# A change to a kernel

A Trainium2 kernel in raw Bass. Each change is traced through the code before it is run; then its result is given, and at the end why.

## The inputs

From the reference program:

~~~python
kernel_name = 'mk_decoder_postln_d2_seqx_r2_1117a1'
~~~

The reference program's inputs, by name, type and shape:

~~~text
x: float32 [8, 100, 512]
ctx_1024: float32 [8, 722, 512]
mask_BxS2_ik0: int32 [8, 722]
L0_attn_lmlg: float32 [512]
L0_attn_theta: float32 [512]
L0_attn_last_conv_init: float32 [512]
L0_xattn_Wq: float32 [512, 512]
L0_xattn_bq: float32 [512]
L0_xattn_Wk: float32 [512, 512]
L0_xattn_bk: float32 [512]
L0_xattn_Wv: float32 [512, 512]
L0_xattn_bv: float32 [512]
L0_xattn_Wo: float32 [512, 512]
L0_xattn_bo: float32 [512]
L0_ffn_U1: float32 [512, 128]
L0_ffn_V1: float32 [128, 2048]
L0_ffn_b1: float32 [2048]
L0_ffn_U2: float32 [2048, 128]
L0_ffn_V2: float32 [128, 512]
L0_ffn_b2: float32 [512]
L1_attn_Wq: float32 [512, 512]
L1_attn_Wk: float32 [512, 512]
L1_attn_Wv: float32 [512, 512]
L1_attn_Wo: float32 [512, 512]
L1_attn_gn_weight: float32 [512]
L1_attn_gn_bias: float32 [512]
L1_xattn_Wq: float32 [512, 512]
L1_xattn_Wkv: float32 [512, 1024]
L1_xattn_Wproj: float32 [512, 512]
L1_xattn_bproj: float32 [512]
L1_ffn_w1_w: float32 [2048, 512]
L1_ffn_w1_s: float32 [2048]
L1_ffn_w2_w: float32 [2048, 512]
L1_ffn_w2_s: float32 [2048]
L1_ffn_h1_w: float32 [2048, 2048]
L1_ffn_h1_s: float32 [2048]
L1_ffn_h2_w: float32 [2048, 2048]
L1_ffn_h2_s: float32 [2048]
L1_ffn_w3_w: float32 [512, 2048]
L1_ffn_w3_s: float32 [512]
~~~

## The kernel

This version passes the check below. Parts that the changes do not touch are left out, as marked.

~~~python
import concourse.bass as bass
from concourse import mybir
from contextlib import ExitStack
from collections import namedtuple
NB, T, D = 8, 100, 512
KEYS = 722
H, HD = 16, 32
P = 128
C = D // P
TOK = NB * T
HALF = TOK // 2
G = H // C
FF = 2048
M = FF // P
# ... lines 15 to 33 left out
COL_AT = {}
# ... lines 35 to 37 left out
LN_CONV, LN_ATT0, LN_FFN0, LN_RET, LN_ATT1, LN_FFN1 = (NB * i for i in range(6))
# ... lines 39 to 55 left out
FFN_PAIRS = M // 2 + 2 * M + 2 * C
# ... lines 57 to 61 left out
def decoder_kernel(nc, d):
# ... lines 63 to 77 left out
    with ctx:
# ... lines 79 to 81 left out
        x_res = at("x_res", [T, NB, D], fp32)
# ... lines 83 to 87 left out
        mv = at("mv", [T, 2, 2], fp32)
        veps = at("veps", [T, 2, 1], fp32)
        rstd = at("rstd", [T, 2, 1], fp32)
# ... lines 91 to 141 left out
        assert top[0] <= shared_end + 2 * 4 * C * TOK
        parts = (rinv, lows, oraw)
        top[0] = conv_at
        cin = at("cin", [P, C, TOK], fp32)
# ... lines 146 to 150 left out
        acc = at("acc", [P, C, TOK], fp32)
# ... lines 152 to 156 left out
        f_p, f_q = pair("f_p", [P, TOK]), pair("f_q", [P, TOK])
# ... lines 158 to 162 left out
        qk = [at("q_rope", [P, C, TOK], fp32), at("k_rope", [P, C, TOK], fp32)]
# ... lines 164 to 190 left out
        h_act = at("h_act", [P, M, TOK], fp32)
        hid = pair("hid", [P, M, TOK])
        fw = pair("fw", [P, 2, BLK])
        silu, gated = at("silu", [P, 2, HALF], fp32), at("gated", [P, 2, HALF], fp32)
        q_dram = nc.dram_tensor("q_parts", (2, P, C, TOK), fp32, kind="Internal").ap()
# ... lines 196 to 203 left out
        ln_bank = [psO[:, :], psJ[:, :]]
        bank4 = [t[:, i:i + KA] for i in (0, KA) for t in psS]
        conv_bank = [psO[:, :], psJ[:, :], psT[:, 0:KA], psT[:, KA:2 * KA]]
        def tx_at(n):
            if n // NB == LN_CONV // NB:
# ... lines 209 to 229 left out
        ln_eps, ln_rstd, ln_x = sem("ln_eps"), sem("ln_rstd"), sem("ln_x")
# ... lines 231 to 234 left out
        def sems(prefix, names):
            return namedtuple("Sems", names)(*[sem(prefix + n) for n in names.split()])
        A = sems("att_", "ctx_in0 ctx_in1 more_in late_a late_b ctx_hi ctx_even ctx_odd half_hi half_lo k_mm k_hi k_lo kd_out0 kd_out1 ks_in0 ks_in1 ks_in2 ks_in3 v_mm v_hi v_lo "
                         "q_mm q_hi q_lo q_out0 q_out1 qs_in0 qs_in1 qs_in2 qs_in3 s_mm maxed nm_hi nm t_mm rows_set st_mm exped pt_hi lo_even lo_odd pv_mm "
                         "u_done sums r_done z_done x_done o_sum o_scaled o_biased o_hi o_lo resid_done mask_in mask_done shift "
                         "mask_out pads")
        F = sems("ffn0_", "p_mm p_hi p_lo h_mm h_act h_hi h_lo acc_mm q_hi q_lo")
# ... lines 242 to 248 stand in the diff
                return
            eng.wait_ge(s, v)
        def wait_apart(eng, s, v):
            wait(eng, s, v)
            if not isinstance(v, int):
                eng.sem_inc(apart, 1)
        def block_parts(name, i, w):
# ... lines 256 to 259 left out
            if len(w.hi.shape) == 2:
                sl = slice(wide * i, wide * (i + 1))
                return w.hi[:, sl], w.lo[:, sl], src
            k = wide // w.hi.shape[-1]
            sl = slice(k * i, k * (i + 1))
# ... lines 265 to 287 left out
        def _(sp):
# ... lines 289 to 329 left out
            def queries_out(L, us):
                for u in us:
                    h, m = divmod(u, C)
# ... lines 333 to 461 left out
            for b in range(NB):
                sp.wait_ge(ln_x, LN_LAST + b + 1)
                sp.dma_start(d["out"][b], x_res[:, b, :]).then_inc(out_done, 16)
            sp.wait_ge(out_done, 16 * NB)
        @block.gpsimd
        def _(pool):
            def split_lo(name, i, w):
# ... lines 469 to 471 left out
                nc.gpsimd.tensor_tensor(lo, src, hi, ALU.subtract).then_inc(w_split, 1)
# ... lines 473 to 476 left out
            def half_lo(n, c, i):
                wait_apart(pool, A.half_hi, 8 * n + 4 * i + c + 1)
                src, hi, lo = half_part(c, i)
                nc.gpsimd.tensor_tensor(lo, src, hi, ALU.subtract).then_inc(A.half_lo, 1)
            def odd_probs_lo(L, b, t):
                h = 2 * t + 1
                wait_apart(pool, A.pt_hi, H * (b + NB * L) + h + 1)
                nc.gpsimd.tensor_tensor(pT[:, h % 4, :, T:2 * T], p[:, t % 2, :].rearrange("p (k t) -> p k t", k=NKC),
                                        pT[:, h % 4, :, 0:T], ALU.subtract).then_inc(A.lo_odd, 1)
# ... lines 486 to 500 left out
            def root(n, s):
                wait_apart(pool, ln_mv, n + 1)
                nc.gpsimd.tensor_scalar(veps[:, s, :], mv[:, s, 1:2], EPS, None, ALU.add).then_inc(ln_eps, 1)
                wait_apart(pool, ln_eps, n + 1)
                nc.gpsimd.tensor_tensor(rstd[:, s, :], veps[:, s, :], mhalf[0:T, 0:1], ALU.pow).then_inc(ln_rstd, 1)
            def shift(L, b):
                n = (LN_ATT0, LN_ATT1)[L] + b
                wait_apart(pool, ln_rstd, n + 1)
                nc.gpsimd.tensor_scalar(veps[:, 0, :], mv[:, 0, 0:1], rstd[:, 0, :], -1.0, ALU.mult, ALU.mult)\
                  .then_inc(A.shift, 1)
            def add_bias(L, b, n, done):
                if not (isinstance(n, int) and n == NB):
                    wait_apart(pool, ln_y, n - NB)
                nc.gpsimd.tensor_tensor(resid[:, 0, :], x_res[:, b, :], rows[:, :], ALU.add).then_inc(done, 1)
# ... lines 515 to 544 left out
            for b in range(NB):
                root(LN_CONV + b, b % 2)
            pool.wait_ge(conv_done, C * (NB + 1))
            pool.wait_ge(ln_rstd, LN_CONV + NB)
# ... lines 549 to 558 left out
            root(LN_ATT0 + NB - 1, 0)
            def second_bias(bs):
                for b in bs:
                    wait_apart(pool, tx_mm, LN_ATT0 + b + 1)
                    nc.gpsimd.tensor_tensor(x_res[:, b, :], x_res[:, b, :], rows[:, :], ALU.add).then_inc(ffn0_resid, 1)
            pool.wait_ge(ln_x, LN_ATT0 + NB)
# ... lines 565 to 573 left out
            for b in range(NB // 2):
                root(LN_FFN0 + b, b % 2)
# ... lines 576 to 581 left out
            for u in range(R_UNITS):
                if u < NB // 2:
                    root(LN_FFN0 + NB // 2 + u, u % 2)
# ... lines 585 to 592 left out
                nc.gpsimd.tensor_tensor(cosx[:, u % 2, :].rearrange("p (b t) -> p b t", t=T),
                                        qk[w][:, m, h * HALF:(h + 1) * HALF]
                                        .rearrange("p (b t) -> p b t", t=T),
                                        ctab[:, :].unsqueeze(1).to_broadcast([P, NB // 2, T]), ALU.mult)\
# ... lines 597 to 602 left out
            def keys_lo(b):
                wait_apart(pool, R.kb_hi, b + 1)
                nc.gpsimd.tensor_tensor(kb.lo[:, :, :], qk[1][:, :, bass.ds(b * T, T)], kb.hi[:, :, :], ALU.subtract)\
                  .then_inc(R.k_ready, 1)
            def retention_pool(b, prev=True, before=True, after=True):
                if prev:
                    wait_apart(pool, R.g_dev, b)
                    nc.gpsimd.tensor_tensor(gsq[:, :], gd[:, :], gd[:, :], ALU.mult).then_inc(R.g_sq, 1)
                    wait_apart(pool, R.g_sum2, b)
                    nc.gpsimd.tensor_scalar(geps[:, :], gsum2[:, :], 1.0 / HD, EPS, ALU.mult, ALU.add)\
# ... lines 613 to 615 left out
                if before:
                    root(LN_RET + b - 2, 0)
# ... lines 618 to 622 left out
            with nc.gpsimd.Fori(2, NB - 1) as b:
# ... lines 624 to 639 left out
            def ffn_lo(i, es=range(2)):
                for e in es:
                    wait_apart(pool, w_hi, 2 * i + (BLOCKS["w12"] + e + 1))
                    nc.gpsimd.tensor_tensor(fw.lo[:, e, :], raw[:, e, :], fw.hi[:, e, :], ALU.subtract)\
                      .then_inc(w_split, 1)
            ffn_lo(0, (0,))
            pool.wait_ge(w_split, BLOCKS["w12"] + 1)
# ... lines 647 to 656 stand in the diff
                act.wait_ge(tx_mm, n + 1)
                nc.scalar.activation(xT.hi[:, :, b * T:(b + 1) * T],
                                     tx_at(n).rearrange("p (c t) -> p c t", c=C), ACT.Copy)\
                  .then_inc(tx_hi, 1)
            def weights_hi(name, i, w):
                n = BLOCKS[name] + i
                hi, _, src = block_parts(name, i, w)
                act.wait_ge(raw_in[n % 2], 16 * (n // 2 + 1))
                nc.scalar.activation(hi, src, ACT.Copy).then_inc(w_hi, 1)
            def context_hi(L, c):
# ... lines 667 to 670 left out
                nc.scalar.activation(cT.hi[:, c, :], context_part(c), ACT.Copy).then_inc(A.ctx_hi, 1)
            def half_hi(L, b, c, i):
# ... lines 673 to 680 left out
                nc.scalar.activation(hi, src, ACT.Copy).then_inc(A.half_hi, 1)
            def query_hi(L, u):
# ... lines 683 to 687 left out
                if L == 0:
                    nc.scalar.activation(dst, src, ACT.Identity, bias=col("bq", u % C)).then_inc(A.q_hi, 1)
                else:
                    nc.scalar.activation(dst, src, ACT.Copy).then_inc(A.q_hi, 1)
            def keys_hi(L, b, g, i):
# ... lines 693 to 697 left out
                if L == 0:
                    nc.scalar.activation(dst, psJ[:, 0:kn], ACT.Identity, bias=col("bk", g)).then_inc(A.k_hi, 1)
                else:
                    nc.scalar.activation(dst, psJ[:, 0:kn], ACT.Copy).then_inc(A.k_hi, 1)
            def values_hi(L, b, j):
# ... lines 703 to 707 left out
                nc.scalar.activation(values_at(vv, n, j, 0),
                                     v_bank[j][0:n, 0:D].rearrange("p (r e c) -> p r e c", e=2, c=HD), ACT.Copy)\
                  .then_inc(A.v_hi, 1)
            def attention(L):
                def even_probs(b, t):
# ... lines 713 to 715 left out
                    nc.scalar.activation(pT[:, h % 4, :, 0:T].rearrange("p (i k) t -> p i k t", i=2),
                                         st_view[0].rearrange("p i (k t) -> p i k t", k=HK), ACT.Exp, scale=SCALE)\
                      .then_inc(A.pt_hi, 1)
                    nc.scalar.activation(st_view[0], st_view[0], ACT.Exp, scale=SCALE).then_inc(A.exped, 1)
                def odd_probs(b, t):
# ... lines 721 to 723 left out
                    nc.scalar.activation(p[:, t % 2, :].rearrange("p (i n) -> p i n", i=2), st_view[1],
                                         ACT.Exp, scale=SCALE)
                    nc.scalar.activation(pT[:, h % 4, :, 0:T].rearrange("p (i k) t -> p i k t", i=2),
                                         st_view[1].rearrange("p i (k t) -> p i k t", k=HK), ACT.Exp, scale=SCALE)\
                      .then_inc(A.pt_hi, 1)
                def norm_apply(b):
                    act.wait_ge(A.shift, b + (NB - 1) * L + 1)
                    nc.scalar.activation(x_res[:, b, :], y[:, 0, :], ACT.Identity, bias=veps[:, 0, :],
                                         scale=rstd[:, 0, :]).then_inc(ln_x, 1)
                def max_rows(b, t):
                    act.wait_ge(A.t_mm, PAIRS * (b + NB * L) + t + 1)
                    nc.scalar.activation(qS[STACK:TROWS, 2 * t:2 * t + 2, :],
                                         psS[0][0:3, KEYS:KEYS + 2 * T].rearrange("p (e t) -> p e t", e=2), ACT.Copy)\
                      .then_inc(A.rows_set, 1)
                def sums(b, rinv=rinv):
# ... lines 739 to 741 left out
                    for j in range(G):
                        r = 2 * HD * (1 - j % 2)
                        cp = nc.scalar.activation(rinv[HD * j:HD * (j + 1), :, :], heads_sum[r:r + HD, j:H:G, :], ACT.Copy)
                    cp.then_inc(A.sums, 1)
                def high_values(b, oraw=oraw):
                    for j in range(G):
                        r = HD * (j % 2)
                        cp = nc.scalar.activation(oraw[HD * j:HD * (j + 1), :, :], heads_sum[r:r + HD, j:H:G, :], ACT.Copy)
                    cp.then_inc(A.z_done, 1)
                def output_hi(b, oraw=oraw):
                    act.wait_ge(A.o_biased if L == 0 else A.o_scaled, b + 1 + (NB if L else 0))
                    nc.scalar.activation(oT.hi[:, :, :], oraw[:, :, :], ACT.Copy).then_inc(A.o_hi, 1)
                def batch(b, last, first=False):
                    for t in range(PAIRS):
# ... lines 756 to 775 left out
                        if t == 6 and not first:
                            norm_apply(b - 1)
# ... lines 778 to 798 left out
                with nc.scalar.Fori(1, NB - 1) as b:
# ... lines 800 to 807 left out
            nc.scalar.activation(dec[:, :, :], dec[:, :, :], ACT.Exp, scale=-1.0).then_inc(act_chain, 1)
# ... lines 809 to 815 left out
            for i in range(2):
                keys_hi(0, 0, 0, i)
            for i in range(2):
                weights_hi("wq0", i, wqo)
            for j in range(4):
                values_hi(0, 0, j)
            values_hi(0, 0, 4)
# ... lines 823 to 835 stand in the diff
            act.wait_ge(A.q_mm, 2 * C)
            for i in range(2):
                weights_hi("wo0", i, wqo)
            act.wait_ge(A.pads, 5)
            sums, high_values, output_hi = attention(0)
            for b in range(4):
                transposed_hi(LN_ATT0 + b, b)
            def ffn0_in_hi(h):
                act.wait_ge(F.p_mm, h + 1)
                nc.scalar.activation(f_p.hi[:, h * HALF:(h + 1) * HALF], p_bank[h][:, 0:HALF], ACT.Copy)\
# ... lines 846 to 853 left out
            def ffn0_out_hi(h):
                act.wait_ge(F.acc_mm, M * (h + 1))
                nc.scalar.activation(f_q.hi[:, h * HALF:(h + 1) * HALF], bank4[2 * h][:, 0:HALF], ACT.Copy)\
                  .then_inc(F.q_hi, 1)
            for u in range(2 * M):
                src = h_bank[u % 4][:, 0:HALF]
                act.wait_ge(F.h_mm, u + 1)
                if u % 2 or u > M + 4:
                    wait(act, F.acc_mm, u - 3)
                    nc.scalar.activation(f_g.hi[:, u % 4, :], src, ACT.Gelu_apprx_tanh, bias=col("b1", u % M))
                nc.scalar.activation(src, src, ACT.Gelu_apprx_tanh, bias=col("b1", u % M)).then_inc(F.h_act, 1)
# ... lines 865 to 883 left out
            for u in range(R_UNITS):
                h, w, m = u // (2 * C), u // C % 2, u % C
                act.wait_ge(R.q_mm, u + 1)
                nc.scalar.activation(qk[w][:, m, h * HALF:(h + 1) * HALF], bank4[u % 2][:, 0:HALF],
                                     ACT.Copy).then_inc(R.q_raw, 1)
                if 4 <= u < NB:
                    transposed_hi(LN_FFN0 + u, u)
            def values_in(b):
                ts = bass.ds(b * T, T)
                wait_apart(act, R.v_mm, b)
                nc.scalar.activation(xb.hi[:, :, :], xT.hi[:, :, ts], ACT.Copy)
                nc.scalar.activation(xb.lo[:, :, :], xT.lo[:, :, ts], ACT.Copy).then_inc(R.x_ready, 1)
            def queries_part_hi(b):
                wait_apart(act, R.q_ready, 32 * G * b)
                nc.scalar.activation(qs.hi[:, :, :], qk[0][:, :, bass.ds(b * T, T)], ACT.Copy).then_inc(R.q_hi, 1)
            def operands_hi(b):
                ts = bass.ds(b * T, T)
                wait_apart(act, R.s_mm, C * b)
                nc.scalar.activation(kb.hi[:, :, :], qk[1][:, :, ts], ACT.Copy).then_inc(R.kb_hi, 1)
            def probs_hi(b, g):
                act.wait_ge(R.decayed, C * b + g + 1)
                wait(act, R.pv_mm, C * b + g - 1)
                nc.scalar.activation(pb.hi[:, g % 2, :], p_raw[:, g % 2, :], ACT.Copy).then_inc(R.p_hi, 1)
            def ffn_hi(i, e):
                act.wait_ge(raw_in[e], 16 * i + 16 * (BLOCKS["w12"] // 2 + 1))
                nc.scalar.activation(fw.hi[:, e, :], raw[:, e, :], ACT.Copy).then_inc(w_hi, 1)
            def retention_values_hi(b):
                act.wait_ge(R.v_mm, b + 1)
                wait(act, R.pv_mm, C * b)
                nc.scalar.activation(vb.hi[:, :], psT[0:T, 0:D], ACT.Copy).then_inc(R.v_hi, 1)
            def retention_act(b, cur=True, prev=True, after=True, ahead=True):
# ... lines 915 to 922 left out
                if prev:
                    act.wait_ge(R.to_mm, b)
                    wait(act, R.o_lo, b - 1)
                    for c in range(C):
                        last = nc.scalar.activation(r_o[:, c, :], psJ[:, c * T:(c + 1) * T], ACT.Identity,
                                                    bias=col("gnb", c), scale=col("gnw", c))
                    last.then_inc(R.o_affine, 1)
                    act.wait_ge(R.o_affine, b)
                    nc.scalar.activation(r_oT.hi[:, :, :], r_o[:, :, :], ACT.Copy).then_inc(R.o_hi, 1)
# ... lines 932 to 947 left out
            with nc.scalar.Fori(2, NB - 2) as b:
# ... lines 949 to 987 left out
            def silu_unit(i, q, e):
                act.wait_ge(E.w_mm, 4 * i + q + 1)
                wait_apart(act, E.gated, 4 * i + (q - 1))
                nc.scalar.activation(silu[:, q % 2, :], bank4[q][:, 0:HALF], ACT.Silu,
                                     scale=cols[:, bass.ds(2 * i + (COL_AT["w1s"] + e), 1)])\
                  .then_inc(E.silu, 1)
# ... lines 994 to 998 left out
            silu_unit(0, 0, 0)
            silu_unit(0, 1, 1)
            transposed_hi(LN_ATT1 + NB - 1, NB - 1)
            silu_unit(0, 2, 0)
            ffn_hi(1, 0)
            silu_unit(0, 3, 1)
            ffn_hi(1, 1)
# ... lines 1006 to 1014 stand in the diff
                        act.wait_ge(E.blk_used, 2 * i + (M * stage + o + 1))
                        ffn_hi(pair, 0)
                        if last and o == 1:
                            act.wait_ge(E.act, 2 * M * (stage + 1) - 2)
                            convert(range(M // 2))
                        for h in range(2):
                            wait_apart(act, E.m_mm, 4 * i + (2 * M * stage + 2 * o + h + 1))
                            if stage:
                                act.wait_ge(E.conv_lo, M * stage)
                            nc.scalar.activation(h_act[:, 2 * i + o, h * HALF:(h + 1) * HALF],
                                                 bank4[2 * o + h][:, 0:HALF], ACT.Gelu,
                                                 scale=cols[:, bass.ds(2 * i + (COL_AT[name] + o), 1)])\
                              .then_inc(E.act, 1)
                        ffn_hi(pair, 1)
                with nc.scalar.Fori(0, M // 2 - 1) as i:
# ... lines 1030 to 1036 stand in the diff
                    act.wait_ge(E.blk_used, 2 * M + u + 1)
                    ffn_hi(M // 2 + 2 * M + u + 1, 0)
                wait_apart(act, E.m_mm, 4 * M + u + 1)
                if u == 0:
                    act.wait_ge(E.conv_lo, 2 * M)
                nc.scalar.activation(h_act[:, o, h * HALF:(h + 1) * HALF], bank4[2 * h + o % 2][:, 0:HALF], ACT.Copy,
# ... lines 1043 to 1048 stand in the diff
            def chain(ins):
                link[0] += 1
                ins.then_inc(dve_chain, 1)
                dve.wait_ge(dve_chain, link[0])
            def norm_stats(n, s, src):
                nc.vector.bn_stats(stats[:, s, :], src).then_inc(ln_stat, 1)
                wait_apart(dve, ln_stat, n + 1)
                nc.vector.bn_aggr(mv[:, s, :], stats[:, s, :]).then_inc(ln_mv, 1)
            def norm_apply(n, s, src, b):
                dve.wait_ge(ln_rstd, n + 1)
                nc.vector.tensor_scalar(x_res[:, b, :], src,
                                        mv[:, s, 0:1], rstd[:, s, :], ALU.subtract, ALU.mult).then_inc(ln_x, 1)
            def transposed_lo(n, b):
                dve.wait_ge(tx_hi, n + 1)
                sl = slice(b * T, (b + 1) * T)
                nc.vector.tensor_tensor(xT.lo[:, :, sl],
                                        tx_at(n).rearrange("p (c t) -> p c t", c=C),
                                        xT.hi[:, :, sl], ALU.subtract).then_inc(tx_lo, 1)
            def keys_lo(L, b, g, i):
# ... lines 1068 to 1070 left out
                if L == 0:
                    nc.vector.scalar_tensor_tensor(lo, psJ[:, 0:kn], col("bk", g), hi, ALU.add, ALU.subtract)\
                      .then_inc(A.k_lo, 1)
                else:
                    nc.vector.tensor_tensor(lo, psJ[:, 0:kn], hi, ALU.subtract).then_inc(A.k_lo, 1)
            def query_lo(L, u):
                dve.wait_ge(A.q_hi, 2 * C * L + u + 1)
                hi, lo, src = qst[:, u % 2, 0, :], qst[:, u % 2, 1, :], q_bank[u % 2][:, 0:HALF]
                if L == 0:
                    nc.vector.scalar_tensor_tensor(lo, src, col("bq", u % C), hi, ALU.add, ALU.subtract)\
                      .then_inc(A.q_lo, 1)
                else:
                    nc.vector.tensor_tensor(lo, src, hi, ALU.subtract).then_inc(A.q_lo, 1)
            def values_lo(L, b, j):
                dve.wait_ge(A.v_hi, NKC * (b + NB * L) + j + 1)
                n = key_rows(j)
                nc.vector.tensor_tensor(values_at(vv, n, j, 1),
                                        v_bank[j][0:n, 0:D].rearrange("p (r e c) -> p r e c", e=2, c=HD),
                                        values_at(vv, n, j, 0), ALU.subtract).then_inc(A.v_lo, 1)
            def context_lo(L, c):
                dve.wait_ge(A.ctx_hi, 4 * L + c + 1)
                nc.vector.tensor_tensor(cT.lo[:, c, :], context_part(c), cT.hi[:, c, :], ALU.subtract)\
                  .then_inc((A.ctx_even, A.ctx_odd)[c % 2], 1)
            def attention(L, base):
# ... lines 1095 to 1098 left out
                def low_parts(b, h):
                    dve.wait_ge(A.exped, PAIRS * (b + NB * L) + h // 2 + 1)
                    nc.vector.tensor_tensor(pT[:, h % 4, :, T:2 * T].rearrange("p (i k) t -> p i k t", i=2),
                                            st_view[h % 2].rearrange("p i (k t) -> p i k t", k=HK),
                                            pT[:, h % 4, :, 0:T].rearrange("p (i k) t -> p i k t", i=2), ALU.subtract)\
                      .then_inc((A.lo_even, A.lo_odd)[h % 2], 1)
                def max_parts(b, t):
# ... lines 1106 to 1109 left out
                    nc.vector.tensor_tensor(nmx[:, :, 2], nraw, nmx[:, :, 1], ALU.subtract).then_inc(A.nm, 1)
# ... lines 1111 to 1118 left out
                def outputs(b, parts=parts):
# ... lines 1120 to 1126 left out
                    nc.vector.tensor_tensor(oraw[:, :, :], oraw[:, :, :], rinv[:, :, :], ALU.mult).then_inc(A.o_scaled, 1)
# ... lines 1128 to 1132 left out
                def output_lo(b, oraw=oraw):
                    dve.wait_ge(A.o_hi, b + NB * L + 1)
                    nc.vector.tensor_tensor(oT.lo[:, :, :], oraw[:, :, :], oT.hi[:, :, :], ALU.subtract)\
                      .then_inc(A.o_lo, 1)
                def add_residual(b):
                    dve.wait_ge(A.resid_done, b + NB * L + 1)
                    dve.wait_ge(ln_in, base + b + 1)
                    dve.wait_ge(ln_x, base + b)
# ... lines 1141 to 1182 left out
                with nc.vector.Fori(1, NB - 1) as b:
# ... lines 1184 to 1188 left out
            def reduce_angle(x, n):
                chain(nc.vector.tensor_scalar(n, x, 1.0 / 6.283185307179586, MAGIC, ALU.mult, ALU.add))
                chain(nc.vector.tensor_scalar(n, n, -MAGIC, None, ALU.add))
                for part in TWO_PI:
                    chain(nc.vector.scalar_tensor_tensor(x, n, -part, x, ALU.mult, ALU.add))
            def weights_lo(name, i, w):
# ... lines 1195 to 1197 left out
                nc.vector.tensor_tensor(lo, src, hi, ALU.subtract).then_inc(w_split, 1)
# ... lines 1199 to 1202 left out
            chain(nc.vector.tensor_tensor(dec[:, :, :], kvec[:, :, :],
                                          e1[:, :].unsqueeze(2).to_broadcast([P, C, TAPS]), ALU.mult))
            assert link[0] == CH_DEC
            chain(nc.vector.tensor_tensor(ang[:, :, :], kvec[:, :, :],
                                          th[:, :].unsqueeze(2).to_broadcast([P, C, TAPS]), ALU.mult))
            reduce_angle(ang[:, :, :], turns[:, :, :])
            chain(nc.vector.tensor_scalar(turns[:, :, :], ang[:, :, :], -1.0, None, ALU.mult))
            chain(nc.vector.tensor_tensor(ang[:, :, :], ang[:, :, :], turns[:, :, :], ALU.max))
            chain(nc.vector.tensor_scalar(ang[:, :, :], ang[:, :, :], -1.0, 1.5707963267948966, ALU.mult, ALU.add))
# ... lines 1212 to 1215 left out
            nc.vector.tensor_scalar(maskb[:, :], mask_raw[:, :], 0.0, MASKED, ALU.is_equal, ALU.mult)\
              .then_inc(A.mask_done, 1)
            dve.wait_ge(act_chain, 3)
            chain(nc.vector.tensor_tensor(taps[:, :, :], dec[:, :, :], ang[:, :, :], ALU.mult))
            chain(nc.vector.tensor_tensor(past[:, :, :], taps[:, :, 1:TAPS],
                                          cols4("init", C).unsqueeze(2).to_broadcast([P, C, NB]), ALU.mult))
# ... lines 1222 to 1231 left out
            for k in range(1, NB):
# ... lines 1233 to 1238 left out
                for c in range(C):
                    dve.wait_ge(conv_done, C * (k - 1) + c + 1)
                    nc.vector.scalar_tensor_tensor(acc[:, c, k * T:TOK], cin[:, c, 0:TOK - k * T], taps[:, c, k:k + 1],
                                                   acc[:, c, k * T:TOK], ALU.mult, ALU.add).then_inc(conv_done, 1)
# ... lines 1243 to 1246 left out
            for c in range(C):
                dve.wait_ge(conv_done, C * (NB - 1) + c + 1)
                nc.vector.scalar_tensor_tensor(acc[:, c, :], acc[:, c, :], 1.0, cin[:, c, :], ALU.add, ALU.mult)\
                  .then_inc(conv_done, 1)
            values_lo(0, 0, 3)
            def conv_norm(b):
                dve.wait_ge(ln_in, LN_CONV + b + 1)
                norm_stats(LN_CONV + b, b % 2, conv_bank[b % 4][0:T, :])
# ... lines 1255 to 1261 stand in the diff
                    values_lo(0, 0, 4)
                if b == 5:
# ... lines 1264 to 1275 stand in the diff
            def norm(n, b, s, src, other):
                dve.wait_ge(ln_in, n + 1)
                dve.wait_ge(ln_x, n - 1 if s is not None else n)
                s = s or 0
                nc.vector.tensor_tensor(y[:, s, :], src, other, ALU.add).then_inc(ln_y, 1)
                dve.wait_ge(ln_y, n - NB + 1)
                norm_stats(n, s, y[:, s, :])
            def norms(base, bank, other, before, transposed=False):
                for b in range(NB):
                    before(b)
                    norm(base + b, b, b % 2, bank(b), other(b))
                    if b >= 1:
                        norm_apply(base + b - 1, (b - 1) % 2, y[:, (b - 1) % 2, :], b - 1)
                    if transposed and b >= 4:
                        transposed_lo(base + b - 4, b - 4)
                norm_apply(base + NB - 1, (NB - 1) % 2, y[:, (NB - 1) % 2, :], NB - 1)
                if transposed:
                    for b in range(NB - 4, NB):
                        transposed_lo(base + b, b)
            def ffn0_in_lo(h):
                dve.wait_ge(F.p_hi, h + 1)
                sl = slice(h * HALF, (h + 1) * HALF)
                nc.vector.tensor_tensor(f_p.lo[:, sl], p_bank[h][:, 0:HALF], f_p.hi[:, sl], ALU.subtract)\
# ... lines 1299 to 1306 left out
            def ffn0_out_lo(h):
                dve.wait_ge(F.q_hi, h + 1)
                sl = slice(h * HALF, (h + 1) * HALF)
                nc.vector.tensor_tensor(f_q.lo[:, sl], bank4[2 * h][:, 0:HALF], f_q.hi[:, sl], ALU.subtract)\
                  .then_inc(F.q_lo, 1)
            def ffn0_norm(b):
                dve.wait_ge(ffn0_resid, b + 1)
                norm(LN_FFN0 + b, b, b % 2, ln_bank[b % 2][0:T, :], x_res[:, b, :])
            def ffn0_apply(b):
                norm_apply(LN_FFN0 + b, b % 2, y[:, b % 2, :], b)
            for u in range(2 * M):
                src = h_bank[u % 4][:, 0:HALF]
                dve.wait_ge(F.h_act, u + 1)
# ... lines 1320 to 1323 left out
                nc.vector.tensor_tensor(f_g.lo[:, u % 4, :], src, f_g.hi[:, u % 4, :], ALU.subtract)\
# ... lines 1325 to 1330 left out
                if u == 5:
                    norm_apply(LN_ATT0 + NB - 1, 0, y[:, 0, :], NB - 1)
# ... lines 1333 to 1350 left out
            for u in range(R_UNITS):
# ... lines 1352 to 1355 left out
                nc.vector.tensor_tensor(sinx[:, u % 2, :].rearrange("p (b t) -> p b t", t=T),
                                        bank4b[u % 2][:, 0:HALF].rearrange("p (b t) -> p b t", t=T),
                                        stab[:, :].unsqueeze(1).to_broadcast([P, NB // 2, T]), ALU.mult)\
# ... lines 1359 to 1365 left out
            def queries_part_lo(b):
                ts = bass.ds(b * T, T)
                dve.wait_ge(R.q_hi, b + 1)
                nc.vector.tensor_tensor(qs.lo[:, :, :], qk[0][:, :, ts], qs.hi[:, :, :], ALU.subtract).then_inc(R.q_low, 1)
            heads = lambda t: t.rearrange("t (h e) -> t h e", h=H)
            spread = lambda t: t[:, :].unsqueeze(2).to_broadcast([T, H, HD])
            def retention_values_lo(b):
                dve.wait_ge(R.v_hi, b + 1)
                nc.vector.tensor_tensor(vb.lo[:, :], psT[0:T, 0:D], vb.hi[:, :], ALU.subtract).then_inc(R.v_lo, 1)
            def retention_dve(b, cur=True, prev=True, before=True, after=True):
# ... lines 1376 to 1400 left out
                if before:
                    norm(LN_RET + b - 2, b - 2, None, psT[0:T, KA:KA + D], x_res[:, b - 2, :])
                if cur:
                    p_lo(2)
                if prev:
                    dve.wait_ge(R.g_root, b)
                    nc.vector.tensor_tensor(heads(gd[:, :]), heads(gd[:, :]), spread(groot), ALU.mult)\
# ... lines 1408 to 1410 left out
                if before:
                    norm_apply(LN_RET + b - 2, 0, y[:, 0, :], b - 2)
# ... lines 1413 to 1416 left out
                if prev:
                    dve.wait_ge(R.o_hi, b)
                    nc.vector.tensor_tensor(r_oT.lo[:, :, :], r_o[:, :, :], r_oT.hi[:, :, :], ALU.subtract)\
                      .then_inc(R.o_lo, 1)
                if cur:
# ... lines 1422 to 1424 left out
                    nc.vector.tensor_scalar(gneg[:, :], gsum[:, :], -1.0 / HD, None, ALU.mult).then_inc(R.g_mean, 1)
# ... lines 1426 to 1434 left out
            with nc.vector.Fori(2, NB - 1) as b:
# ... lines 1436 to 1448 left out
            for u in range(2 * C):
                query_lo(1, u)
# ... lines 1451 to 1460 left out
            def gate(i, q, e, first=False):
                dve.wait_ge(E.silu, 4 * i + q + 1)
                if not (first and q < 2):
                    dve.wait_ge(E.g_lo, 4 * i + q - 1)
                nc.vector.scalar_tensor_tensor(gated[:, q % 2, :], bank4b[q][:, 0:HALF],
                                               cols[:, bass.ds(2 * i + (COL_AT["w2s"] + e), 1)],
                                               silu[:, q % 2, :], ALU.mult, ALU.mult).then_inc(E.gated, 1)
            def gate_parts(i, q, e, h):
                sl = (slice(None), 2 * i + e, slice(h * HALF, (h + 1) * HALF))
                dve.wait_ge(E.gated, 4 * i + q + 1)
                nc.vector.tensor_copy(hid.hi[sl], gated[:, q % 2, :]).then_inc(E.g_hi, 1)
                dve.wait_ge(E.g_hi, 4 * i + q + 1)
                nc.vector.tensor_tensor(hid.lo[sl], gated[:, q % 2, :], hid.hi[sl], ALU.subtract).then_inc(E.g_lo, 1)
# ... lines 1474 to 1477 left out
            for q in range(4):
                gate(0, q, q % 2, True)
                gate_parts(0, q, q % 2, q // 2)
                if q == 0:
                    add_residual(NB - 1)
                    norm_stats(LN_ATT1 + NB - 1, 0, y[:, 0, :])
                    norm_apply(LN_ATT1 + NB - 1, 0, y[:, 0, :], NB - 1)
                if q == 1:
# ... lines 1486 to 1496 stand in the diff
                B = b + NB * L
                k0, kn = HALVES[i]
                if 0 in cs:
                    wait(pe, A.k_lo, 8 * B + 2 * g + i)
                for c in cs:
                    if g == 0 and not weights and c in (0, 2):
                        pe.wait_ge(A.half_lo, 8 * (b - 1 + (NB - 1) * L) + 4 * i + c + 2)
# ... lines 1504 to 1506 left out
                    sl = slice(P * g, P * (g + 1))
# ... lines 1508 to 1527 left out
            def transpose_x(n, b):
                pe.wait_ge(ln_x, n + 1)
                if n // NB not in (LN_ATT0 // NB, LN_ATT1 // NB):
                    wait(pe, tx_lo, n - (0 if LN_FFN0 <= n < LN_FFN0 + NB // 2 else 1 if n // NB in (LN_CONV // NB, LN_FFN0 // NB) else 3))
                for c in range(C):
                    mm = nc.tensor.transpose(tx_at(n)[:, c * T:(c + 1) * T], x_res[:, b, c * P:(c + 1) * P],
                                             ident[0:T, 0:T])
                mm.then_inc(tx_mm, 1)
            def query(L, w, u):
                h, m = divmod(u, C)
                wait(pe, A.q_lo, 2 * C * L + u - 1)
                for c in range(C):
                    sl, tk = slice(P * m, P * (m + 1)), slice(h * HALF, (h + 1) * HALF)
                    mm = three(q_bank[u % 2][:, 0:HALF], (w.hi[:, c, sl], w.lo[:, c, sl]),
                               (xT.hi[:, c, tk], xT.lo[:, c, tk]), c == 0, c == C - 1)
                mm.then_inc(A.q_mm, 1)
            def attention(L, base):
                def scores(b, h):
                    B = b + NB * L
                    g, j = divmod(h, G)
# ... lines 1548 to 1565 left out
                def scores_turned(b, h):
                    B = b + NB * L
                    g, j = divmod(h, G)
# ... lines 1569 to 1654 left out
                with nc.tensor.Fori(1, NB - 1) as b:
# ... lines 1656 to 1664 left out
            def conv_transposed(b):
                if b == 1:
                    pe.wait_ge(A.k_lo, 2)
                if b == 2:
                    pe.wait_ge(A.v_lo, 4)
                wait(pe, ln_x, LN_CONV + b - 3)
                for c in range(C):
                    mm = nc.tensor.transpose(conv_bank[b % 4][0:T, c * P:(c + 1) * P], acc[:, c, b * T:(b + 1) * T],
                                             ident[:, :])
                mm.then_inc(ln_in, 1)
            pe.wait_ge(conv_done, C * (NB + 1))
            for b in range(4):
                conv_transposed(b)
            values(0, 0, 4)
            transpose_x(LN_CONV, 0)
            conv_transposed(4)
            transpose_x(LN_CONV + 1, 1)
            conv_transposed(5)
            values(0, 0, 5)
# ... lines 1684 to 1699 stand in the diff
            pe.wait_ge(A.pads, 5)
            output = attention(0, LN_ATT0)
            def ffn0_in(h):
                pe.wait_ge(tx_lo, LN_ATT0 + NB // 2 * (h + 1))
                tk = slice(h * HALF, (h + 1) * HALF)
                for c in range(C):
                    mm = three(p_bank[h][:, 0:HALF], (u1.hi[:, c, :], u1.lo[:, c, :]),
                               (xT.hi[:, c, tk], xT.lo[:, c, tk]), c == 0, c == C - 1)
# ... lines 1708 to 1714 left out
            def ffn0_product(b):
                wait(pe, ln_y, LN_FFN0 - NB + b - 1)
                tk = slice(b * T, (b + 1) * T)
                three(ln_bank[b % 2][0:T, :], (f_q.hi[:, tk], f_q.lo[:, tk]), (v2.hi[:, :], v2.lo[:, :]),
                      True, True).then_inc(ln_in, 1)
            for u in range(2 * M + 2):
# ... lines 1721 to 1724 left out
                if u < 2 * M:
                    h, m = divmod(u, M)
                    if m == 0:
                        pe.wait_ge(F.p_lo, h + 1)
                    ms, tk = slice(P * m, P * (m + 1)), slice(h * HALF, (h + 1) * HALF)
                    wait(pe, F.h_lo, u - 3)
                    three(h_bank[u % 4][:, 0:HALF], (v1.hi[:, ms], v1.lo[:, ms]), (f_p.hi[:, tk], f_p.lo[:, tk]),
                          True, True).then_inc(F.h_mm, 1)
                if u >= 2:
                    h, m = divmod(u - 2, M)
# ... lines 1735 to 1753 left out
            for u in range(R_UNITS + 1):
                if u < R_UNITS:
# ... lines 1756 to 1759 left out
                    for c in range(C):
                        sl, tk = slice(P * m, P * (m + 1)), slice(h * HALF, (h + 1) * HALF)
                        mm = three(bank4[u % 2][:, 0:HALF], ((rqo, rk)[w].hi[:, c, sl], (rqo, rk)[w].lo[:, c, sl]),
                                   (xT.hi[:, c, tk], xT.lo[:, c, tk]), c == 0, c == C - 1)
# ... lines 1764 to 1839 left out
            with nc.tensor.Fori(1, NB - 1) as b:
# ... lines 1841 to 1863 left out
            def gate_unit(q, e, h):
                tk = slice(h * HALF, (h + 1) * HALF)
                for k, bank in ((0, bank4[q]), (C, bank4b[q])):
                    for c in range(C):
                        ws = slice(P * (k + c), P * (k + c + 1))
                        mm = three(bank[:, 0:HALF], (fw.hi[:, e, ws], fw.lo[:, e, ws]),
                                   (xT.hi[:, c, tk], xT.lo[:, c, tk]), c == 0, c == C - 1)
                mm.then_inc(E.w_mm, 1)
            def gate_units(i):
                for e in range(2):
                    pe.wait_ge(w_split, 2 * i + (BLOCKS["w12"] + e + 1))
                    for h in range(2):
                        q = 2 * e + h
                        pe.wait_ge(E.gated, 4 * i + q - 3)
# ... lines 1878 to 1893 left out
            with nc.tensor.Fori(1, M // 2) as i:
                gate_units(i)
            for stage, name in enumerate(("h1", "h2")):
                def step(i, stage=stage, name=name):
                    for o in range(2):
                        if not stage and isinstance(i, int):
                            pe.wait_ge(E.gated, 2 * M - 2 + 2 * o)
                        for e in range(2):
                            pe.wait_ge(w_split, 4 * i + (BLOCKS[name] + 2 * o + e + 1))
                            if e == 0 and (stage or not isinstance(i, int)):
                                pe.wait_ge(E.act, 4 * i + (2 * M * stage + 2 * o - 2))
                            for k in range(M // 2):
                                kk = M // 2 * e + k
                                if stage and o == 0:
                                    pe.wait_ge(E.conv_lo, M * (stage - 1) + kk + 1)
                                for h in range(2):
                                    if not stage and isinstance(i, int) and o == 0:
                                        pe.wait_ge(E.g_lo, 2 * kk + h + 1 if kk > 1 else 4)
                                    ws, tk = slice(P * k, P * (k + 1)), slice(h * HALF, (h + 1) * HALF)
                                    mm = three(bank4[2 * o + h][:, 0:HALF], (fw.hi[:, e, ws], fw.lo[:, e, ws]),
                                               (hid.hi[:, kk, tk], hid.lo[:, kk, tk]), kk == 0, kk == M - 1)
                                    if kk == M - 1:
                                        mm.then_inc(E.m_mm, 1)
                            if e == 0:
                                mm.then_inc(E.blk_used, 1)
                if stage == 0:
                    step(0)
                with nc.tensor.Fori(0 if stage else 1, M // 2) as i:
                    step(i)
            def out_transposes(b):
                pe.wait_ge(E.act, 4 * M + C * (1 + b // (NB // 2)))
                wait(pe, ln_y, LN_FFN1 - NB + b - 1)
                for c in range(C):
                    mm = nc.tensor.transpose(ln_bank[b % 2][0:T, c * P:(c + 1) * P], h_act[:, c, b * T:(b + 1) * T],
                                             ident[:, :])
                mm.then_inc(ln_in, 1)
            for u in range(2 * C):
                h, o = divmod(u, C)
                tk = slice(h * HALF, (h + 1) * HALF)
                for e in range(2):
                    pe.wait_ge(w_split, BLOCKS["w3"] + 2 * u + e + 1)
                    if e == 0:
                        pe.wait_ge(E.act, 4 * M + u - 1)
                    for k in range(M // 2):
# ... lines 1938 to 1943 stand in the diff
                    mm.then_inc((E.blk_used, E.m_mm)[e], 1)
                if u == C:
                    out_transposes(0)
                    out_transposes(1)
                if u == C + 1:
                    out_transposes(2)
                    out_transposes(3)
            for b in range(NB // 2, NB):
                out_transposes(b)
def kernel(**inputs):
# ... lines 1954 to 1967 left out
    x = f["x"].reshape(TOK, D)
    arrays = {}
    arrays["xT"] = np.ascontiguousarray(x.T.reshape(C, P, TOK).transpose(1, 0, 2))
# ... lines 1971 to 2019 left out
~~~

## The check

Each version is built for the chip and then run in the instruction-level simulator with its race detector on. The run must end, and the outputs must be finite and agree with the reference within bounds. A version can fail by a data race, a semaphore race, a deadlock, NaN or inf, wrong values, a read of memory that it has not written, or a refusal by the build. The simulator fills memory that was never written with NaN and refuses most reads of bytes that still belong to an earlier tile.

## Change 1, to the kernel above

~~~diff
--- before.py
+++ after.py
@@ -242,7 +242,7 @@
         R = sems("ret_", "tables_in q_mm q_raw rot_mm cos sin rope zero kb_hi k_ready x_ready q_hi q_low q_ready v_mm v_hi "
                          "v_lo s_mm decayed p_hi p_lo pv_mm g_sum g_mean g_dev g_sq g_sum2 g_eps g_root g_norm to_mm "
                          "o_affine o_hi o_lo")
-        E = sems("ffn1_", "blk_used w_mm silu gated g_hi g_lo m_mm act conv_hi conv_lo")
+        E = sems("ffn1_", "shift blk_used w_mm silu gated g_hi g_lo m_mm act conv_hi conv_lo")
         rows_in, apart = sem("rows_in"), sem("apart")
         def wait(eng, s, v):
             if isinstance(v, int) and v <= 0:
@@ -647,10 +647,17 @@
             low_values(1, NB - 1, end_parts[1])
             ffn_lo(0, (1,))
             root(LN_ATT1 + NB - 1, 0)
-            with nc.gpsimd.Fori(1, FFN_PAIRS) as i:
+            with nc.gpsimd.Fori(1, FFN_PAIRS - 2) as i:
                 ffn_lo(i)
-            for b in range(NB):
+            for i in range(FFN_PAIRS - 2, FFN_PAIRS):
+                ffn_lo(i)
+                for b in range(2):
+                    root(LN_FFN1 + 2 * (i - FFN_PAIRS + 2) + b, b)
+            for b in range(NB // 2, NB):
                 root(LN_FFN1 + b, b % 2)
+                pool.wait_ge(ln_rstd, LN_FFN1 + b + 1)
+                nc.gpsimd.tensor_scalar(veps[:, b % 2, :], mv[:, b % 2, 0:1], rstd[:, b % 2, :], -1.0, ALU.mult, ALU.mult)\
+                  .then_inc(E.shift, 1)
         @block.scalar
         def _(act):
             def transposed_hi(n, b):
@@ -823,13 +830,13 @@
             transposed_hi(LN_CONV, 0)
             transposed_hi(LN_CONV + 1, 1)
             values_hi(0, 0, 5)
-            for b in range(2, 5):
+            for b in range(2, 4):
                 transposed_hi(LN_CONV + b, b)
             act.wait_ge(A.mask_out, 16)
             for u in range(2 * C):
                 query_hi(0, u)
-                if u < 3:
-                    transposed_hi(LN_CONV + 5 + u, 5 + u)
+                if u < 4:
+                    transposed_hi(LN_CONV + 4 + u, 4 + u)
             for i in range(2):
                 keys_hi(0, 0, 1, i)
             keys_hi(0, 0, 2, 0)
@@ -1006,9 +1013,9 @@
             with nc.scalar.Fori(1, M // 2) as i:
                 silus(i)
             for stage, name in enumerate(("h1s", "h2s")):
-                def convert(ks, stage=stage):
+                def convert(ks, stage=stage, tk=slice(0, TOK)):
                     for k in ks:
-                        nc.scalar.activation(hid.hi[:, k, :], h_act[:, k, :], ACT.Copy).then_inc(E.conv_hi, 1)
+                        nc.scalar.activation(hid.hi[:, k, tk], h_act[:, k, tk], ACT.Copy).then_inc(E.conv_hi, 1)
                 def two_chunks(i, last=False, stage=stage, name=name):
                     for o in range(2):
                         pair = 2 * i + (M // 2 + M * stage + o + 1)
@@ -1030,7 +1037,11 @@
                     two_chunks(i)
                 two_chunks(M // 2 - 1, last=True)
                 act.wait_ge(E.act, 2 * M * (stage + 1))
-                convert(range(M // 2, M))
+                if stage == 0:
+                    convert(range(M // 2, M))
+                else:
+                    convert(range(M // 2, M), tk=slice(0, HALF))
+                    convert(range(M // 2, M), tk=slice(HALF, TOK))
             for u in range(2 * C):
                 h, o = divmod(u, C)
                 if u < 2 * C - 1:
@@ -1043,6 +1054,10 @@
                                      scale=cols[:, COL_AT["w3s"] + o:COL_AT["w3s"] + o + 1]).then_inc(E.act, 1)
                 if u < 2 * C - 1:
                     ffn_hi(M // 2 + 2 * M + u + 1, 1)
+            for b in range(NB // 2, NB):
+                act.wait_ge(E.shift, b - NB // 2 + 1)
+                nc.scalar.activation(x_res[:, b, :], y[:, b % 2, :], ACT.Identity, bias=veps[:, b % 2, :],
+                                     scale=rstd[:, b % 2, :]).then_inc(ln_x, 1)
         @block.vector
         def _(dve):
             link = [0]
@@ -1255,7 +1270,7 @@
             def conv_apply(b):
                 norm_apply(LN_CONV + b, b % 2, conv_bank[b % 4][0:T, :], b)
             conv_norm(0)
-            for b in range(1, NB):
+            for b in range(1, NB - 1):
                 conv_norm(b)
                 conv_apply(b - 1)
                 if b == 2:
@@ -1264,12 +1279,15 @@
                     values_lo(0, 0, 5)
                 if b >= 3:
                     transposed_lo(LN_CONV + b - 3, b - 3)
+            conv_apply(NB - 2)
+            query_lo(0, 0)
+            conv_norm(NB - 1)
+            transposed_lo(LN_CONV + 4, 4)
             conv_apply(NB - 1)
-            transposed_lo(LN_CONV + 5, 5)
-            for u in range(2 * C):
+            for u in range(1, 2 * C):
                 query_lo(0, u)
-                if u < 2:
-                    transposed_lo(LN_CONV + 6 + u, 6 + u)
+                if u < 4:
+                    transposed_lo(LN_CONV + 4 + u, 4 + u)
             for i in range(2):
                 keys_lo(0, 0, 1, i)
             inverse_sums, outputs, output_lo, add_residual = attention(0, LN_ATT0)
@@ -1486,11 +1504,18 @@
                     transposed_lo(LN_ATT1 + NB - 1, NB - 1)
             with nc.vector.Fori(1, M // 2) as i:
                 gates(i)
-            for k in range(2 * M):
-                dve.wait_ge(E.conv_hi, k + 1)
-                nc.vector.tensor_tensor(hid.lo[:, k % M, :], h_act[:, k % M, :], hid.hi[:, k % M, :], ALU.subtract)\
+            for n in range(2 * M + M // 2):
+                k, tk = n % M, slice(0, TOK)
+                if n >= M + M // 2:
+                    h, k = divmod(n - M - M // 2, M // 2)
+                    k, tk = k + M // 2, slice(h * HALF, (h + 1) * HALF)
+                dve.wait_ge(E.conv_hi, n + 1)
+                nc.vector.tensor_tensor(hid.lo[:, k, tk], h_act[:, k, tk], hid.hi[:, k, tk], ALU.subtract)\
                   .then_inc(E.conv_lo, 1)
-            norms(LN_FFN1, lambda b: ln_bank[b % 2][0:T, :], lambda b: x_res[:, b, :], lambda b: None)
+            for b in range(NB):
+                norm(LN_FFN1 + b, b, b % 2, ln_bank[b % 2][0:T, :], x_res[:, b, :])
+                if 1 <= b <= NB // 2:
+                    norm_apply(LN_FFN1 + b - 1, (b - 1) % 2, y[:, (b - 1) % 2, :], b - 1)
         @block.tensor
         def _(pe):
             def keys(L, b, g, i, weights=None, cs=range(C)):
@@ -1684,16 +1709,16 @@
             transpose_x(LN_CONV + 2, 2)
             conv_transposed(6)
             transpose_x(LN_CONV + 3, 3)
-            conv_transposed(7)
-            transpose_x(LN_CONV + 4, 4)
             pe.wait_ge(w_split, BLOCKS["wq0"] + 2)
             pe.wait_ge(A.v_lo, NKC)
             for u in range(2 * C):
                 if u % C == 0:
                     pe.wait_ge(tx_lo, LN_CONV + NB // 2 * (1 + u // C))
                 query(0, wqo, u)
-                if u < 3:
-                    transpose_x(LN_CONV + 5 + u, 5 + u)
+                if u == 0:
+                    conv_transposed(7)
+                if u < 4:
+                    transpose_x(LN_CONV + 4 + u, 4 + u)
             for i in range(2):
                 keys(0, 0, 1, i)
             pe.wait_ge(A.q_lo, 2 * C)
@@ -1938,6 +1963,8 @@
                         kk = M // 2 * e + k
                         if u == 0:
                             pe.wait_ge(E.conv_lo, M + kk + 1)
+                        if u == C and kk == M // 2:
+                            pe.wait_ge(E.conv_lo, 2 * M + M // 2)
                         ws = slice(P * k, P * (k + 1))
                         mm = three(bank4[2 * h + o % 2][:, 0:HALF], (fw.hi[:, e, ws], fw.lo[:, e, ws]),
                                    (hid.hi[:, kk, tk], hid.lo[:, kk, tk]), kk == 0, kk == M - 1)
~~~

### Trace

1. Hunks in diff order:
- `E` gains a semaphore `shift`.
- Pool: the last `ffn_lo` trips are unrolled with FFN1 roots 0 to 3 between them. Roots 4 to 7 are each followed by a `tensor_scalar` that writes `veps[:, b % 2, :]` and increments `E.shift`.
- Act, conv part: `transposed_hi(4)` moves after `query_hi(0, 0)`.
- Act, FFN1: `convert` takes a token slice. In stage 1, chunks 8 to 15 are converted in two halves.
- Act, end: four activations write `x_res[:, 4..7, :]` and increment `ln_x`.
- DVE, conv: `query_lo(0, 0)` moves before `conv_norm(7)`, and `transposed_lo(4)` to `(7)` are moved.
- DVE, FFN1: 40 `hid.lo` steps instead of 32. `norms` is replaced by a loop that applies only b = 0 to 3.
- PE: `conv_transposed(7)` and `transpose_x(4)` follow `query(0, wqo, 0)`. There is a new wait on `E.conv_lo` at `u == C`.

2. Semaphore total. The printed lists hold 59 in `A`, 10 in `F`, about 33 in `R` and now 11 in `E`, plus a few dozen single names. One more stays well below the 256 that the Trainium skill gives a NeuronCore.

3. Pool unrolling: can roots placed among the `ffn_lo` calls block the weights that PE needs? FFN_PAIRS = 8 + 32 + 8 = 48, so pairs 46 and 47 serve w3 units u = 6 and 7.
- Roots 0 and 1 run after `ffn_lo(46)`. They need `norm(40)` and `norm(41)`, hence `out_transposes(0)` and `(1)`, which PE issues at u = 4 with `E.act` at 4M + 4 (act of u = 3). Pair 46 is not needed for that.
- Roots 2 and 3 follow `ffn_lo(47)` and need the transposes issued at u = 5. Those wait for `ln_y` 33 and 34, the adds of norms 0 and 1, which need no root.
- Act's `ffn_hi(47)` waits for `E.blk_used` 2M + 7, which PE gives in u = 6 with pair 46. That pair was split before roots 0 and 1.
No cycle is present.

4. Convert counts. `E.conv_hi` goes to 16 in stage 0, 24 after chunks 0 to 7 of stage 1, 32 after the first halves of chunks 8 to 15, and 40 after the second halves.
- DVE n = 16..23 gives k = 0..7 on full rows. n = 24 gives h = 0, k = 8; n = 31 gives h = 0, k = 15; n = 32 gives h = 1, k = 8; n = 39 gives h = 1, k = 15. This matches act's order.
- PE at u = 0 waits for `M + kk + 1`, at most 32, which covers the h = 0 halves that u = 0..3 read. At u = 4 and kk = 8 it waits for 2M + M // 2 = 40, before the first h = 1 read of chunks 8 to 15.
- Act at u = 0 still waits for `E.conv_lo` 32 before it overwrites `h_act[:, 0..3]`. DVE read those rows at n = 16..19, and chunks 8 to 15 are not overwritten by w3.
This closes.

5. Conv part: is there a cycle in the new order?
- `query(0, wqo, 0)` waits for `tx_lo` 4. DVE issues `transposed_lo(0..3)` at b = 3..6, before `conv_apply(6)`, and act issues `transposed_hi(0..3)` before the mask wait.
- DVE `query_lo(0, 0)` needs `query_hi(0, 0)`, which needs that query. `conv_norm(7)` then needs `conv_transposed(7)`, which PE issues next and which waits for `ln_x` 4.
- `transpose_x(4)` needs `ln_x` 5 and `tx_lo` 3. `transposed_hi(4)` follows `query_hi(0)`, and `transposed_lo(4)` follows `conv_norm(7)`.
- u = 1: `transpose_x(5)` needs `tx_lo` 4. u = 2: `query` needs `q_lo` 1, and `transpose_x(6)` needs `tx_lo` 5. u = 3: `q_lo` 2 and `tx_lo` 6, both given by DVE's u = 1 trip and what precedes it. `transpose_x(7)` needs `ln_x` 8 from `conv_apply(7)`, which stands before that loop.
No cycle. The banks behind `q_bank` and the conv branch of `tx_at` are in left-out lines, so a bank overlap cannot be tested there.

6. New operands. The Pool `tensor_scalar` has SBUF operands only, in the form `shift` already uses. Act's bias and scale are `[T, 1]` SBUF pointers, which the Trainium skill allows for an ACTIVATE. The new write to `veps` follows a wait for `ln_rstd` n + 1, so the pow that read `veps` is complete. `root(46)` reuses slot 0 only after `norm(46)`, which waits for `ln_x` 45, intended to mean that apply 4 is done.

7. Who increments `ln_x` near the hand-over from DVE to act? LN_FFN1 = 40. The DVE trips are:
- b = 3: `norm(43)`, apply 2.
- b = 4: `norm(44)`, then apply 3, which waits for `ln_rstd` 44 and takes the count from 43 to 44.
- b = 5: `norm(45)`, which waits for `ln_x` `n - 1` = 44.
Act's first apply is b = 4. It waits only for `E.shift` 1. That chain is: `bn_aggr` of `norm(44)` gives `ln_mv` 45, then `root(44)`, then the shift on Pool, then act.

8. Is apply 3 before act's apply 4? `norm(44)` waits for `ln_x` 43, so applies 0 to 2 are complete. Apply 3 stands after `bn_aggr` of `norm(44)` on the DVE queue, so nothing in the chain of step 7 passes through it. `root(44)` waits for `ln_mv`, the shift waits for `ln_rstd`, and act waits for `E.shift`. None of these waits for `ln_x` 44. Pool's root 3 precedes root 4, but that only lets apply 3 start; it does not show it done. The two increments of `ln_x`, on VectorE and ScalarE, are therefore unordered.

9. Does some wait depend on which comes first? Two do. `norm(45)` waits for 44, which apply 0, 1, 2 and act's 4 can satisfy. The output loop has `sp.wait_ge(ln_x, LN_LAST + b + 1)`; if LN_LAST is the last norm's base, 40, the b = 3 wait is 44. Met by act's increment, it would let the DMA read `x_res[:, 3, :]` while apply 3 has not written it. The Trainium skill describes the engines as running in parallel and synchronised only through semaphores, so likely timing (apply 3 is short, the Pool chain long) is no order.

10. Contrast with the attention hand-over, where act applies first and DVE applies last: `add_residual(b)` has `dve.wait_ge(ln_x, base + b)`, so every earlier apply is complete before the new statistics. In the new loop, `norm(44)` demands one less than that. Later trips: act's 5 needs `norm(45)`, and DVE issues no further applies after 3, so the fault is confined to the pair 3 and 4.

11. Forecast. The split conversion, Pool unrolling and conv reordering trace clean on the printed lines. The deciding fault is `ln_x`: two engines' increments, unordered, either of which can meet the wait for 44. The stale read of `x_res[:, 3, :]` by the output DMA is its consequence, and would count as a data race if reported in that form. The values would likely be right in the simulated timing, so the race detector is the expected reporter, naming the semaphore.

Verdict before the run: it fails with a semaphore race (chance of passing: 10 in 100).

### Result

The version failed with a semaphore race.

~~~text
SemaphoreRace: Activation (I-4149) increments semaphore 116:ln_x from 44 to 45 and is not ordered after SP (I-1231)'s wait for it >= 44, which can be met by DVE (I-6246) (incremented it to 44) and also by this update: on hardware the wait may pass after either.
~~~

## Trying a fix

Steps 7 to 9 found this fault: DVE (I-6246), apply 3, gives `ln_x` 44; Activation (I-4149) is act's b = 4 apply; SP (I-1231) is the output wait for 44. Act must wait until apply 3 has counted, which also makes `norm(45)`'s wait sound.

~~~diff
--- before.py
+++ after.py
@@ -1057,4 +1057,5 @@
             for b in range(NB // 2, NB):
                 act.wait_ge(E.shift, b - NB // 2 + 1)
+                act.wait_ge(ln_x, LN_FFN1 + b)
                 nc.scalar.activation(x_res[:, b, :], y[:, b % 2, :], ACT.Identity, bias=veps[:, b % 2, :],
                                      scale=rstd[:, b % 2, :]).then_inc(ln_x, 1)
~~~

At b = 4 act now waits for 44, which only DVE's apply 3 can complete, so its increment to 45 follows every increment that SP's wait counted. Later trips wait for act's own preceding count. Apply 3 needs root 3 and nothing from act's tail, so no cycle arises, and no count changes. The remaining risk is a second fault that this report hid, likeliest among the left-out bank assignments of the conv part. Chance of passing: 85 in 100.

The patched version passed the check.

The run confirms that no race on `ln_x` is reported any more and that nothing else in the change fails the check; the patched version was not run on a chip. The patch cures the fault and gives up the overlap of act's apply 4 with apply 3; at b = 5 to 7 the wait is for act's own preceding apply to complete. That SP's wait is the output loop's rests on `LN_LAST`, which is left out.

## Why change 1 failed

The deciding rule is the race detector's: for a wait for at least a count, an increment that the wait did not count is safe when it is ordered after the wait or after the increments that the wait counted. Before the change, `norms` made every FFN1 increment of `ln_x` on DVE. A run on a chip could store stale rows; that was not tried.

The trace in hindsight. The forecast was right. Step 8 decided it: "None of these waits for `ln_x` 44", and step 9 named the output wait at 44. Step 9 rested on a guess, "if LN_LAST is the last norm's base, 40", because that definition is left out; the message's count fits it. Step 5 left the conv bank overlap open because `q_bank` and the conv branch of `tx_at` are left out; the patched version keeps those conv lines and passed the check.

To carry over. When a change moves some increments of a counting semaphore to a second engine, check for each wait for a count around the hand-over that every increment which the wait should not count is ordered after the wait, or after the increments that it counts.
